# A change to a kernel

A Trainium2 kernel in raw Bass. Each change is traced through the code before it is run; then its result is given, and at the end why.

## The inputs

The reference program's inputs, by name, type and shape:

~~~text
x: float32 [2, 256, 128]
ctx_1024: float32 [2, 512, 128]
mask_BxS2_bf1: bool [2, 512]
mask_BxS2_bk0: bool [2, 512]
L0_attn_Wq: float32 [128, 128]
L0_attn_Aq: float32 [128, 8]
L0_attn_Bq: float32 [8, 128]
L0_attn_Wk: float32 [128, 128]
L0_attn_Ak: float32 [128, 8]
L0_attn_Bk: float32 [8, 128]
L0_attn_Wv: float32 [128, 128]
L0_attn_Av: float32 [128, 8]
L0_attn_Bv: float32 [8, 128]
L0_attn_Wp: float32 [128, 128]
L0_xattn_ln1_s: float32 [128]
L0_xattn_ln1_b: float32 [128]
L0_xattn_lnc_s: float32 [128]
L0_xattn_lnc_b: float32 [128]
L0_xattn_Wq: float32 [128, 1024]
L0_xattn_Wkv: float32 [128, 2048]
L0_xattn_null_kv: float32 [2, 64]
L0_xattn_Wo: float32 [1024, 128]
L0_xattn_lno_s: float32 [128]
L0_xattn_lno_b: float32 [128]
L0_ffn_gate_w: float32 [8, 128]
L0_ffn_balance_bias: float32 [8]
L0_ffn_w1: float32 [8, 256, 128]
L0_ffn_w2: float32 [8, 128, 256]
L1_attn_Wq: float32 [128, 128]
L1_attn_bq: float32 [128]
L1_attn_Wk: float32 [128, 128]
L1_attn_bk: float32 [128]
L1_attn_Wv: float32 [128, 128]
L1_attn_bv: float32 [128]
L1_attn_Wo: float32 [128, 128]
L1_attn_bo: float32 [128]
L1_xattn_Wq: float32 [128, 128]
L1_xattn_bq: float32 [128]
L1_xattn_Wk: float32 [128, 128]
L1_xattn_bk: float32 [128]
L1_xattn_Wv: float32 [128, 128]
L1_xattn_bv: float32 [128]
L1_xattn_Wo: float32 [128, 128]
L1_xattn_bo: float32 [128]
L1_ffn_gate_w: float32 [64, 128]
L1_ffn_gate_b: float32 [64]
L1_ffn_w1: float32 [64, 88, 128]
L1_ffn_w2: float32 [64, 128, 88]
L1_ffn_w3: float32 [64, 88, 128]
L1_ffn_ws1: float32 [176, 128]
L1_ffn_ws2: float32 [128, 176]
L1_ffn_ws3: float32 [176, 128]
~~~

## The kernel

This version passes the check below. Parts that the changes do not touch are left out, as marked.

~~~python
from contextlib import ExitStack
import numpy as np
import concourse.bass as bass
from concourse import mybir
P = 128
B, T, S2 = 2, 256, 512
N = B * T
NT = N // P
H = 16
DH = P // H
XC = 8
XD = 64
# ... lines 13 to 62 left out
def decoder(nc, x, ctx, mask_x0, mask_x1, consts, halfs, cols, rows, gate_rows, lora, w_a0, w_x0, wq_t_x0, wo_x0, null_kv,
            gate0, w_e0, w_a1, w_x1, w_out, gate1, w13_e1, w2_e1, ws13, ws2, out):
    with ExitStack() as stack:
# ... lines 66 to 69 left out
        ps = stack.enter_context(nc.psum_tensor("ps", [P, 8, 512], F32))
        PT_BANK, O_BANK, Y_BANK = 4, 6, 7
# ... lines 72 to 109 left out
        OT = sb("OT", [P, T])
# ... lines 111 to 121 left out
        RZ = sb("RZ", [P, T])
# ... lines 123 to 256 left out
        class att:
# ... lines 258 to 270 left out
            heads = sem("att_heads")
            inverse = sem("att_inverse")
            divided = sem("att_divided")
# ... lines 274 to 288 left out
        class x0:
            q_ps = sem("x0_q_ps")
# ... lines 291 to 302 left out
            inverse = sem("x0_inverse")
# ... lines 304 to 449 left out
        def _(pool):
# ... lines 451 to 486 left out
            for v in range(2 * UNITS):
# ... lines 488 to 490 left out
                pool.wait_ge(x0.inverse, v + 1)
                if v not in DVE_HEADS:
                    for q in range(2):
                        last = nc.gpsimd.tensor_scalar(SR[:, v % HR, q, 0:S2], SR[:, v % HR, q, 0:S2], XI[:, v % HR, q:q + 1],
                                                       None, ALU.mult)
                    last.then_inc(x0.probs, 1)
                nc.gpsimd.tensor_tensor(PNN[:, 2 * b:2 * b + 2, h:h + 1], SR[:, v % HR, :, S2:SW],
                                        XI[:, v % HR, :].unsqueeze(2), ALU.mult).then_inc(x0.null_p, 1)
# ... lines 499 to 539 left out
        def _(pe):
# ... lines 541 to 574 left out
                        pe.wait_ge(att.exps, 2 * g)
                    else:
                        pe.wait_ge(att.neg, g)
                for q in range(2):
                    for i in range(4):
                        rows = slice(32 * i, 32 * i + 32)
                        last = nc.tensor.matmul(ps[:, i, q * P:q * P + (q + 1) * P],
                                                QT[rows, b * T + q * P:b * T + (q + 1) * P],
                                                keys[rows, r, b * T:b * T + (q + 1) * P], start=True, stop=True)
                        if q == 1:
                            last.then_inc(att.scores, 1)
            def flip(g):
                for k in range(2):
                    pe.wait_ge(att.exps, 2 * g + k + 1)
                    if g and k and by_dve(g - 1):
                        pe.wait_ge(att.flip_dve, dve_flips(g))
                    elif g:
                        pe.wait_ge(att.flip_act, act_flips(g) - (k == 0 and not by_dve(g - 1)))
                    for j in range(2 if stage_of(g) == A1 else 3):
                        last = nc.tensor.transpose(ps[:, PT_BANK + k, j * P:(j + 1) * P],
                                                   SRA[:, g % RING_A, k, j * P:(j + 1) * P], ident)
                    last.then_inc(att.flipped, 1)
            def attend_two(g):
                stage, j, (b, _, r) = stage_of(g), seq_of(g), place_of(g)
# ... lines 599 to 605 stand in the diff
                                     skip_group_check=True)
                    pe.wait_ge(att.vm, j + 1)
                pe.wait_ge(att.flip_act, act_flips(g + 2))
                if by_dve(g + 1):
                    pe.wait_ge(att.flip_dve, dve_flips(g + 2))
                for first in (0, T):
                    for c in range(T // W if stage == A1 else 2):
                        for i in range(4):
                            if stage == A1:
                                span, probs, v = slice(c * W, (c + 1) * W), slice(c * W, (c + 1) * W), VM[:, r, 4 * b + c]
                            else:
                                span, probs = slice(c * P, T), slice(c * T, BLK if c else T)
                                v = VX[:, b, r, c] if stage == X1 else VM[:, r, 4 * b + 1 + c]
                            last = nc.tensor.matmul(
                                ps[32 * i:32 * i + 32, O_BANK, first + span.start:first + span.stop],
                                ones[:, int(stage == A1 and c == 0), r, :] if first else v[:, i, :],
                                PTA[:, (g + i // 2) % RING_A, i % 2, probs],
                                start=False, stop=False, skip_group_check=True)
                last.then_inc(att.heads, 2)
            def attention(steps, between, scored=0):
                for t in range(len(steps)):
                    g = step_units(steps, t)
                    if t >= scored and g is not None:
                        if stage_of(g) == A1:
                            score_a1(g)
                        elif g % 2 == 0:
                            score_two(g)
                    if step_units(steps, t - 2) is not None:
                        flip(steps[t - 2])
                    g = step_units(steps, t - 4)
                    if g is not None and g % 2 == 0:
# ... lines 637 to 647 stand in the diff
            def zeros_early(n):
                for _ in range(n):
                    nc.tensor.matmul(ps[:, 1, 0:P], zh[:], zh[:], start=True, stop=True)
            pe.wait_ge(const_ready, 1)
            zeros_early(14)
            pe.wait_ge(ld.lora, 16)
            for k in range(3):
                last = nc.tensor.matmul(ps[:, 0, k * P:(k + 1) * P], lora_sb[:, k, :], lora_sb[:, 3 + k, :],
                                        start=True, stop=True)
            last.then_inc(weff_ps, 1)
            zeros_early(12)
            pe.wait_ge(ld.x, 16)
            pe.wait_ge(ld.ident, 16)
            turn(X)
            zeros_early(6)
            pe.wait_ge(ld.consts, 16)
            pe.wait_ge(weff, 1)
            pe.wait_ge(turned_out, 1)
            def project_a0(b, q, k, v):
                part = XT[:, b * T:(b + 1) * T]
                if k is not None:
                    nc.tensor.matmul(k, wa0[:, 1, :], part, start=True, stop=True).then_inc(att.k_ps, 1)
                if q is not None:
                    nc.tensor.matmul(q, wa0[:, 0, :], part, start=True, stop=True).then_inc(att.q_ps, 1)
# ... lines 672 to 676 left out
            project_a0(0, ps[:, PT_BANK, 0:T], ps[:, O_BANK, 0:T], ps[:, Y_BANK, 0:T])
# ... lines 678 to 759 left out
                                         start=(c == 0), stop=False)
                    last = nc.tensor.matmul(ps[:, J_BANK, first + t * P:first + (t + 1) * P],
                                            PNT[:, b * T + t * P:b * T + (t + 1) * P], nvo[:], start=False, stop=True)
                last.then_inc(x0.out, 1)
            def logits(b):
                pe.wait_ge(ld.late, LATE)
                for t in range(2):
                    last = nc.tensor.matmul(ps[:, J_BANK, T + t * E0:T + (t + 1) * E0],
                                            XT[:, b * T + t * P:b * T + (t + 1) * P], g0w[:], start=True, stop=True)
                last.then_inc(e0.logits, 1)
            def between_a0(t):
                if t == 1:
                    pe.wait_ge(att.vm, 1)
                    null_weights()
                if t == 3:
                    pe.wait_ge(x0.nvo, 1)
                    project_a0(1, None, ps[:, Y_BANK, 0:T], ps[:, Y_BANK, T:2 * T])
                if t == 5:
                    pe.wait_ge(att.vm, 2)
                    pe.wait_ge(att.km, 8)
                    project_a0(1, ps[:, Y_BANK, 0:T], None, None)
                if t == 6:
                    pe.wait_ge(att.q, 2)
                    turn(CN[:, 0:4], nm.CN0)
# ... lines 784 to 806 stand in the diff
            attention(A0_STEPS, between_a0)
            pe.wait_ge(x0.q, 2)
# ... lines 809 to 815 stand in the diff
                        turn(XN, nm.PRE_1, J_BANK, (2, 3), T)
                    if u == 5:
                        null_scores(1, J_BANK, T)
                    if u == 10:
                        null_probs(0, T)
                    if u == 11:
                        pe.wait_ge(x0.out_copied, 1)
                    project_q(u + 2)
                if u == 15:
                    turn(X, nm.POST_0, J_BANK, (0, 1))
                if u >= 1:
                    x0_flip(2 * u - 2)
                if u + 1 < UNITS:
                    pe.wait_ge(x0.q, min(u + 3, UNITS))
                    if u == 4:
                        pe.wait_ge(turned_out, 5)
                    if u == 5:
                        pe.wait_ge(x0.sn, 2)
# ... lines 834 to 839 stand in the diff
                    if u == 2:
                        pe.wait_ge(att.resid, 2)
                    x0_attend(u - 2)
                if u + 1 < UNITS:
                    pe.wait_ge(x0.k, u + 2)
                    project_v(u + 1)
                if u == 10:
                    pe.wait_ge(x0.v, u + 2)
                    x0_out(0, 0)
            pe.wait_ge(turned_out, 6)
            logits(0)
            def hidden(n):
                b, e = n // E0, n % E0
                if n >= 2:
                    pe.wait_ge(e0.silu, n - 1)
                else:
                    pe.wait_ge(x0.neg, 2 * UNITS)
                for k in range(2):
                    last = nc.tensor.matmul(ps[:, n % 2, k * T:(k + 1) * T], e0w[:, e, 0, k * P:(k + 1) * P],
                                            XT[:, b * T:(b + 1) * T], start=True, stop=True)
                last.then_inc(e0.hidden, 1)
            def expert_out(n):
                e = n % E0
                pe.wait_ge(e0.silu, n + 1)
# ... lines 864 to 879 left out
            def window_queries(b):
                pe.wait_ge(turned_out, 9 + b)
                part = XTP[:, b, W:]
                nc.tensor.matmul(ps[:, Y_BANK, T:2 * T] if b else ps[:, O_BANK, 0:T], wa1[:, 1, :], part,
# ... lines 884 to 949 left out
                pe.wait_ge(turned_out, 11 + b)
                nc.tensor.matmul(ps[:, Y_BANK, T:2 * T], wx1[:, 0, :], XT[:, b * T:(b + 1) * T],
                                 start=True, stop=True).then_inc(att.q_ps, 1)
            def between_l1(t):
                if t == 0:
                    pe.wait_ge(e0.acc, 2 * E0)
                if t == 1:
                    for _ in range(4):
                        nc.tensor.matmul(ps[:, O_BANK, :], zh[:], hs[:, G_ONE:G_ONE + 512], start=True, stop=True,
                                         skip_group_check=True)
                if t == 2:
                    pe.wait_ge(att.vm, 3)
                    turn(X, nm.E0_1, Y_BANK, (2, 3))
                if t == 3:
                    window_queries(1)
                if t == 5:
                    pe.wait_ge(att.q, 4)
                    pe.wait_ge(att.km, 16)
                    window_values(1)
                if t == 7:
                    pe.wait_ge(att.vm, 4)
                    context(0)
                if t == 9:
# ... lines 973 to 999 stand in the diff
                for t in range(2):
                    tile = 2 * b + t
                    last = nc.tensor.matmul(ps[:, PT_BANK + b, t * E1:(t + 1) * E1], XT[:, tile * P:(tile + 1) * P], g1w[:],
                                            start=True, stop=True)
                last.then_inc(e1.logits, 1)
            def shared_hidden(b, parts):
                for k in parts:
                    last = nc.tensor.matmul(ps[0:F1, k, b * T:(b + 1) * T], ws13_sb[:, k, :], XT[:, b * T:(b + 1) * T],
                                            start=True, stop=True)
                if b and 3 in parts:
                    last.then_inc(e1.zh_ps, 1)
            def places(b):
                pe.wait_ge(e1.sel, ROUTE_STEPS * b + CHOSEN)
                for t in range(2):
                    tile = 2 * b + t
                    for j in range(tile + 1):
                        g = G_CUM if j == tile else G_ONE
                        last = nc.tensor.matmul(ps[:, PT_BANK + b, T + t * E1:T + (t + 1) * E1], hs[:, g:g + P], SELh[:, j, :],
                                                start=(j == 0), stop=(j == tile))
                last.then_inc(e1.count_ps, 1)
            def keep_busy(n):
                for _ in range(n):
                    nc.tensor.matmul(ps[:, O_BANK, :], zh[:], hs[:, G_ONE:G_ONE + 512], start=True, stop=True,
# ... lines 1023 to 1029 left out
            out_proj(5)
# ... lines 1031 to 1061 left out
            for t in range(NT):
                for k in range(2):
                    nc.tensor.matmul(ps[:, O_BANK, t * P:(t + 1) * P], ZH[:, k, t * P:(t + 1) * P], ws2_sb[:, k, :],
# ... lines 1065 to 1095 left out
            def scatter(t):
                pe.wait_ge(e1.ys, t + 1)
                for i in range(NT):
                    last = nc.tensor.matmul(ps[:, O_BANK, i * P:(i + 1) * P], PM[:, t % RING, i * P:(i + 1) * P],
# ... lines 1100 to 1116 left out
        def _(act):
# ... lines 1118 to 1193 left out
                last.then_inc(x0.exps, 1)
            def v_out(u, bank=6):
                act.wait_ge(x0.v_ps, u + 1)
                nc.scalar.copy(VC[:, u % 3].rearrange("p t d -> p (t d)"), ps[:, bank, :]).then_inc(x0.v, 1)
            def x0_flip_out(v):
                act.wait_ge(x0.flipped, 2 * v + 2)
                if v >= HR:
                    act.wait_ge(x0.heads, v // 2 - 1)
                nc.scalar.copy(TR[v % HR][:, 2:4, :].rearrange("p t q -> p (t q)"), ps[:, 5, :]).then_inc(x0.flip_act, 1)
            turn_out(1, XT[:], ps[:, Y_BANK, :])
            queries(0, ps[:, PT_BANK, 0:T])
            values(0, ps[:, Y_BANK, 0:T])
            def between_a0(t):
                if t == 1:
                    act.wait_ge(x0.nvo_ps, 1)
                    nc.scalar.copy(nvo[:], ps[0:H, Y_BANK, 0:P])
                    nc.scalar.copy(WN[:], ps[:, Y_BANK, P:P + H]).then_inc(x0.nvo, 1)
                if t == 4:
                    values(1, ps[:, Y_BANK, T:2 * T])
                if t == 6:
                    queries(1, ps[:, Y_BANK, 0:T])
                if t == 7 or t == 9:
                    k = (t - 7) // 2
                    act.wait_ge(ld.small, SMALL)
# ... lines 1218 to 1230 stand in the diff
            q_out(1, Y_BANK)
            for u in range(UNITS):
                if u + 2 < UNITS:
                    q_out(u + 2)
                if u == 4:
                    x0_queries(1, 5, ps[:, 6, T:2 * T])
                if u == 5:
                    null_scores(1, 6, T)
                if u == 10:
                    act.wait_ge(x0.pnt_ps, 1)
                    nc.scalar.copy(PNT[:, 0:T], ps[0:H, 6, T:2 * T]).then_inc(x0.pnt, 1)
                if u == 15:
                    turn_out(6, XT[:, 0:T], ps[:, 6, 0:T])
                if u >= 1:
                    x0_flip_out(2 * u - 2)
                x0_exps(2 * u)
                if u + 1 < UNITS:
                    k_out(u + 1)
                x0_exps(2 * u + 1)
                if u >= 1:
                    x0_flip_out(2 * u - 1)
                if u + 1 < UNITS:
                    v_out(u + 1)
                if u == 10:
# ... lines 1255 to 1273 left out
            turn_out(7, CT[:], ps[:, PT_BANK, :])
            act.wait_ge(x1m.mean_ps, 1)
            nc.scalar.copy(MC[:], ps[:, PT_BANK + 1, 0:B]).then_inc(x1m.mean, 1)
            for n in range(4, E0):
                silu(n)
            turn_out(8, XT[:, T:2 * T], ps[:, 6, 0:T])
            gates(1)
            for n in range(E0, 2 * E0):
                silu(n)
                if n == E0 + 3:
                    act.wait_ge(const_ready, 3)
                    turn_out(9, XTP[:, 0, W:], ps[:, Y_BANK, 0:T])
                if n == E0 + 5:
                    queries(2, ps[:, PT_BANK, 0:T])
                    values(2, ps[:, Y_BANK, :])
            nc.scalar.preload_act_table(ACT.Exp)
            def between_l1(t):
                if t == 2:
                    turn_out(10, XTP[:, 1, W:], ps[:, Y_BANK, 0:T])
                if t == 4:
                    queries(3, ps[:, Y_BANK, 0:T])
                if t == 6:
                    values(3, ps[:, Y_BANK, :])
                if t == 8:
# ... lines 1298 to 1312 stand in the diff
                act.wait_ge(e1.low, b + 1)
                for t in range(2):
                    tile = 2 * b + t
                    last = nc.scalar.activation(EX[:, tile, :], ps[:, PT_BANK + b, t * E1:(t + 1) * E1], ACT.Exp,
                                                bias=NMX[:, tile:tile + 1], accum_out=SX[:, tile:tile + 1])
                last.then_inc(e1.ex, 1)
            gate_exps(0)
            turn_out(14, XT[:, T:2 * T], ps[:, Y_BANK, 0:T])
            gate_exps(1)
            act.wait_ge(e1.zh_ps, 1)
            nc.scalar.activation(ZG[:], ps[0:F1, 0:2, :], ACT.Silu).then_inc(e1.z_silu, 1)
            for g in range(8):
                act.wait_ge(e1.gather_ps, g + 1)
                nc.scalar.copy(XBT[:, :, 8 * g:8 * g + 8].rearrange("p e s -> p s e"),
                               ps[:, gather_bank(g), :].rearrange("p (s e) -> p s e", s=8)).then_inc(e1.gather_act, 1)
            def turned_weights(t):
                act.wait_ge(e1.pw_t, t - FETCHED + 1)
                if t >= FETCHED + RING:
                    act.wait_ge(e1.added, t - FETCHED - RING + 1)
                nc.scalar.copy(PM[:, t % RING, :], ps[:, t % 2, :]).then_inc(e1.pm, 1)
            def expert_silu(t):
                act.wait_ge(e1.hidden, t + 1)
                if t >= HIDDEN:
                    act.wait_ge(e1.hg, t - HIDDEN + 1)
# ... lines 1337 to 1363 left out
        def _(dve):
# ... lines 1365 to 1378 left out
            def norm_apply(n, src, dst):
                dve.wait_ge(ln_rstd, n + 1)
                for t, s in enumerate(norm_slots(n)):
                    nc.vector.tensor_scalar(dst[:, t, :], src[:, t, :], mv[:, s, 0:1], rstd[:, s:s + 1],
                                            ALU.subtract, ALU.mult).then_inc(ln_done, 1)
            def lows(g):
# ... lines 1385 to 1398 left out
                        last = nc.vector.tensor_tensor_reduce(
                            out=SRA[:, slot, k, cols], in0=ps[:, bank + k, cols], in1=terms[:, cols],
                            scale=1.0, scalar=3e38, op0=ALU.add, op1=ALU.min,
                            accum_out=MN[:, slot, 2 * k + q:2 * k + q + 1])
                last.then_inc(att.neg, 1)
                dve.wait_ge(att.neg, g + 1)
                if stage == A0:
                    i = g % PAIRS_A
                    nc.vector.tensor_tensor(NM[:, slot, :], MN[:, slot, :], cs[:, C_SL + 4 * i:C_SL + 4 * i + 4],
                                            ALU.mult).then_inc(att.peak, 1)
                else:
                    nc.vector.tensor_scalar(NM[:, slot, :], MN[:, slot, :], peak_limit[:], None,
                                            ALU.min).then_inc(att.peak, 1)
            def flip_out(g):
                if g >= RING_A:
                    dve.wait_ge(att.heads, g - RING_A + 1)
                dve.wait_ge(att.flipped, 2 * g + 2)
                nc.vector.tensor_copy(PTA[:, g % RING_A, 1, :], ps[:, PT_BANK + 1, 0:BLK]).then_inc(att.flip_dve, 1)
            def attention(steps, between, seen=0):
                for t in range(len(steps)):
                    if t >= seen and steps[t] is not None:
                        lows(steps[t])
                    g = step_units(steps, t - 2)
# ... lines 1422 to 1432 stand in the diff
                if j >= B:
                    dve.wait_ge(att.based, j - B + 1)
                nc.vector.tensor_tensor(R[:, tiles], ps[:, Y_BANK, 0:T].rearrange("p (t d) -> p t d", t=2),
                                        (XB if j >= B else X)[:, tiles], ALU.add).then_inc(att.resid, 1)
                dve.wait_ge(att.resid, j + 1)
            def half(buffer, b):
                return buffer[:, 2 * b:2 * b + 2]
            def keys(j, src, bias):
                stage, b = j // B, j % B
                dve.wait_ge(att.k_ps, j + 1)
                for r in range(4):
                    dst, mask = (KX if stage == X1 else KM)[:, r, b * T:(b + 1) * T], cs[:, C_KM + r:C_KM + r + 1]
                    if bias is None:
                        nc.vector.tensor_scalar(dst, src, mask, None, ALU.mult).then_inc(att.km, 1)
                    else:
                        nc.vector.tensor_scalar(dst, src, bias, mask, ALU.add, ALU.mult).then_inc(att.km, 1)
            dve.wait_ge(weff_ps, 1)
            dve.wait_ge(ld.w_a0, 16)
            nc.vector.scalar_tensor_tensor(wa0[:], ps[:, 0, 0:3 * P].rearrange("p (k d) -> p k d", k=3), 2.0,
                                           wa0[:], ALU.mult, ALU.add).then_inc(weff, 1)
            dve.wait_ge(ld.consts, 16)
            keys(0, ps[:, O_BANK, 0:T], None)
            dve.wait_ge(ld.null, 32)
            nc.vector.tensor_scalar(nk2[:], cs[:, C_HALF:C_HALF + 2], nkv[:, 0:1], None, ALU.mult)
            nc.vector.tensor_scalar(nv16[:].rearrange("p c h -> p (c h)"), cs[:, C_NH:C_NH + XC * H], nkv[:, 1:2],
                                    None, ALU.mult).then_inc(x0.null_w, 1)
            def between_a0(t):
                if t == 1:
                    dve.wait_ge(ld.ctx, 16)
                    norm_stats(nm.CN0, C[:, 0:4], EPS_X)
                if t == 2:
                    norm_apply(nm.CN0, C[:, 0:4], CN[:, 0:4])
                if t == 4:
                    dve.wait_ge(att.vm, 2)
                    keys(1, ps[:, Y_BANK, 0:T], None)
                if t == 5:
                    norm_stats(nm.CN1, C[:, 4:8], EPS_X)
                if t == 6:
                    norm_apply(nm.CN1, C[:, 4:8], CN[:, 4:8])
                if t == 8:
# ... lines 1473 to 1489 stand in the diff
                b, h = u // XC, 2 * (u % XC) + k
                if v >= HR:
                    dve.wait_ge(x0.flipped, 2 * (v - HR) + 2)
                for q in range(2):
                    dve.wait_ge(x0.scores, 4 * u + 2 * q + k + 1)
                    last = nc.vector.tensor_tensor_reduce(out=SR[:, v % HR, q, 0:S2], in0=ps[:, 2 * k + q, :],
                                                          in1=negpad[:, b, :], scale=1.0,
                                                          scalar=SN[:, 2 * b + q, h:h + 1],
                                                          op0=ALU.add, op1=ALU.min, accum_out=XM[:, v % HR, q:q + 1])
                last.then_inc(x0.neg, 1)
            def inverse(v):
                dve.wait_ge(x0.exps, v + 1)
                if v >= HR:
                    dve.wait_ge(x0.null_p, v - HR + 1)
                nc.vector.reciprocal(XI[:, v % HR, :], XS[:, v % HR, :]).then_inc(x0.inverse, 1)
                if v in DVE_HEADS:
                    dve.wait_ge(x0.inverse, v + 1)
                    for q in range(2):
                        last = nc.vector.tensor_scalar(SR[:, v % HR, q, 0:S2], SR[:, v % HR, q, 0:S2], XI[:, v % HR, q:q + 1],
                                                       None, ALU.mult)
                    last.then_inc(x0.probs_dve, 1)
            def x0_flip_out(v):
                dve.wait_ge(x0.flipped, 2 * v + 1)
                if v >= HR:
                    dve.wait_ge(x0.heads, v // 2 - 1)
                nc.vector.tensor_copy(TR[v % HR][:, 0:2, :].rearrange("p t q -> p (t q)"), ps[:, 4, :]).then_inc(x0.flip_dve, 1)
            def attended_out(u):
                dve.wait_ge(x0.heads, u + 1)
                nc.vector.tensor_copy(attended(u), ps[:, 7, (u % 2) * T:(u % 2 + 1) * T]).then_inc(x0.oc, 1)
            def affine(b):
                dve.wait_ge(ln_done, normed(nm.OUT_1 if b else nm.OUT_0))
                nc.vector.tensor_tensor(half(R, b), half(XN, b), row[:, 0, :].unsqueeze(1).broadcast_to([P, 2, P]),
                                        ALU.mult).then_inc(x0.affine, 1)
                dve.wait_ge(x0.affine, 2 * b + 1)
                dve.wait_ge(x0.base, 1)
                nc.vector.tensor_tensor(half(R, b), half(R, b), half(XB, b), ALU.add).then_inc(x0.affine, 1)
                dve.wait_ge(x0.affine, 2 * b + 2)
            dve.wait_ge(x0.sn, 1)
            for u in range(UNITS):
                x0_lows(2 * u)
                if u >= 1:
                    x0_flip_out(2 * u - 2)
                x0_lows(2 * u + 1)
                inverse(2 * u)
                if u == 0:
                    resid(1)
                if u >= 1:
                    x0_flip_out(2 * u - 1)
                inverse(2 * u + 1)
                if u == 1:
                    norm_stats(nm.A0_1, half(R, 1), EPS_POST)
                if u == 2:
                    norm_apply(nm.A0_1, half(R, 1), half(X, 1))
                    norm_stats(nm.PRE_1, half(X, 1), EPS_X)
                if u == 3:
                    norm_apply(nm.PRE_1, half(X, 1), half(XN, 1))
                if u == 11:
                    dve.wait_ge(x0.out_copied, 1)
                    norm_stats(nm.OUT_0, half(XN, 0), EPS_X)
                if u == 12:
                    norm_apply(nm.OUT_0, half(XN, 0), half(XN, 0))
                    affine(0)
                    norm_stats(nm.POST_0, half(R, 0), EPS_POST)
                if u == 13:
                    norm_apply(nm.POST_0, half(R, 0), half(X, 0))
                if u >= 2:
# ... lines 1556 to 1569 left out
            def route(b):
# ... lines 1571 to 1574 left out
                then(nc.vector.reciprocal(gs, ez))
                nc.vector.tensor_tensor(gt, by_rival(gs), by_expert(gs), ALU.is_gt)
                then(nc.vector.tensor_tensor(eq, by_rival(gs), by_expert(gs), ALU.is_equal))
                then(nc.vector.tensor_tensor(eq.rearrange("p t a b -> p t (a b)"), eq.rearrange("p t a b -> p t (a b)"),
                                             cs[:, C_LT:C_ROW].unsqueeze(1).broadcast_to([P, 2, E0 * E0]), ALU.mult))
                then(nc.vector.tensor_tensor(gt, gt, eq, ALU.add))
                then(nc.vector.tensor_reduce(rk, gt, AX, ALU.add))
                then(nc.vector.scalar_tensor_tensor(sg, rk, K0 - 0.5, gs, ALU.is_lt, ALU.mult))
                then(nc.vector.tensor_reduce(sm, sg, AX, ALU.add))
                then(nc.vector.tensor_scalar(sm, sm, 1e-6, None, ALU.add))
                then(nc.vector.reciprocal(iv, sm))
                then(nc.vector.tensor_tensor(half(comb0, b), sg, iv.unsqueeze(2).broadcast_to([P, 2, E0]), ALU.mult))
            def accumulate(n):
# ... lines 1588 to 1591 left out
                for t in range(2):
                    tile = 2 * b + t
                    last = nc.vector.scalar_tensor_tensor(R[:, tile, :], ps[:, 2 + n % 2, t * P:(t + 1) * P],
                                                          comb0[:, tile, e:e + 1], (R if e else X)[:, tile, :],
                                                          ALU.mult, ALU.add)
# ... lines 1597 to 1616 left out
            nc.vector.tensor_scalar(scaled_bq[:, 0:1], vec[:, 4:5], -DH ** -0.5, None, ALU.mult)
            nc.vector.tensor_scalar(scaled_bq[:, 1:2], vec[:, 7:8], -DH ** -0.5, None, ALU.mult).then_inc(x1m.bias, 1)
            dve.wait_ge(x1m.flag, 1)
            nc.vector.tensor_scalar(peak_limit[:], all_out[:], BIG * 1e6, 1e20, ALU.mult, ALU.add).then_inc(x1m.flag, 1)
            nc.vector.tensor_scalar(keep[:], all_out[:], -1.0, 1.0, ALU.mult, ALU.add).then_inc(x1m.flag, 1)
            accumulate(4)
            dve.wait_ge(x1m.value_ps, 1)
            nc.vector.tensor_scalar(MVB[:], ps[:, PT_BANK + 1, B:2 * B], all_out[:], vec[:, 9:10], ALU.mult,
# ... lines 1625 to 1627 left out
            nc.vector.tensor_scalar(wout[:, 2], wout[:, 2], keep[:], None, ALU.mult).then_inc(x1m.kept, 1)
# ... lines 1629 to 1639 left out
            for n in range(E0, 2 * E0):
                if n == 2 * E0 - 1:
                    lows(L1_STEPS[0])
                accumulate(n)
                if n == E0 + 1:
                    nc.vector.tensor_scalar(negrel[:], cs[:, C_REL:C_REL + BLK].unsqueeze(1).broadcast_to([P, B, BLK]),
                                            1e20, BIG, ALU.is_ge, ALU.mult).then_inc(x1m.rel, 1)
                if n == E0 + 2:
                    dve.wait_ge(x1m.rel, 1)
                    nc.vector.scalar_tensor_tensor(negrel[:, :, 0:P], shown[:, :, 0:P], BIG, negrel[:, :, 0:P],
                                                   ALU.mult, ALU.add)
                    nc.vector.scalar_tensor_tensor(negrel[:, :, P:BLK], shown, BIG, negrel[:, :, P:BLK],
                                                   ALU.mult, ALU.add).then_inc(x1m.rel, 1)
                if n == E0 + 5:
                    keys(2, ps[:, O_BANK, 0:T], vec[:, 5:6])
            dve.wait_ge(e0.acc, 2 * E0)
            norm_stats(nm.E0_1, half(R, 1), EPS_POST)
            def between_l1(t):
                if t == 0:
                    norm_apply(nm.E0_1, half(R, 1), half(X, 1))
                if t == 4:
                    dve.wait_ge(att.q, 4)
                    keys(3, ps[:, Y_BANK, T:2 * T], vec[:, 5:6])
                if t == 8:
                    dve.wait_ge(att.vm, 5)
                    keys(4, ps[:, Y_BANK, 0:T], vec[:, 8:9])
                if t == 10:
# ... lines 1667 to 1680 stand in the diff
                    dve.wait_ge(x1m.rel, 2)
                    dve.wait_ge(x1m.flag, 3)
            attention(L1_STEPS, between_l1, 1)
            chosen = [0]
            def then1(ins):
                chosen[0] += 1
                ins.then_inc(e1.sel, 1)
                dve.wait_ge(e1.sel, chosen[0])
            def each(a):
                return a.unsqueeze(2).broadcast_to([P, 2, E1])
            def gate_peak(b):
                dve.wait_ge(e1.logits, b + 1)
                then1(nc.vector.tensor_reduce(half(MX, b), ps[:, PT_BANK + b, 0:2 * E1].rearrange("p (t e) -> p t e", t=2),
                                              AX, ALU.max))
                nc.vector.tensor_scalar(half(NMX, b), half(MX, b), -1.0, None, ALU.mult).then_inc(e1.low, 1)
            def two_parts(b):
                dve.wait_ge(ln_done, normed(nm.X1_1 if b else nm.X1_0))
                nc.vector.tensor_copy(half(XH, b), half(X, b)).then_inc(e1.parts, 1)
                dve.wait_ge(e1.parts, 2 * b + 1)
                nc.vector.tensor_tensor(half(XL, b), half(X, b), half(XH, b), ALU.subtract).then_inc(e1.parts, 1)
            def gate_scores(b):
                dve.wait_ge(e1.ex, b + 1)
                then1(nc.vector.reciprocal(half(MX, b), half(SX, b)))
                then1(nc.vector.tensor_tensor(half(SC, b), half(EX, b), each(half(MX, b)), ALU.mult))
                nc.vector.memset(half(SB, b)[:, :, E1:], MARK)
                then1(nc.vector.tensor_tensor(half(SB, b)[:, :, 0:E1], half(SC, b),
                                              grow[:, E0:].unsqueeze(1).broadcast_to([P, 2, E1]), ALU.add))
                for t in (2 * b, 2 * b + 1):
                    last = nc.vector.max(T8[:, t, :], SB[:, t, 0:E1])
                then1(last)
            def choose(b):
                then1(nc.vector.memset(half(T8, b)[:, :, K1:], MARK))
                for t in (2 * b, 2 * b + 1):
                    last = nc.vector.match_replace(out=RP[:, t, :], in_to_replace=T8[:, t, :], in_values=SB[:, t, :],
                                                   imm_value=-MARK)
                then1(last)
                then1(nc.vector.tensor_tensor(half(SEL, b), half(RP, b)[:, :, 0:E1], half(SB, b)[:, :, 0:E1], ALU.is_lt))
                then1(nc.vector.tensor_copy(half(SELh, b), half(SEL, b)))
                assert chosen[0] == ROUTE_STEPS * b + CHOSEN, chosen
                then1(nc.vector.tensor_tensor(half(WT, b), half(SEL, b), half(SC, b), ALU.mult))
            def queue(b):
                dve.wait_ge(e1.count_ps, b + 1)
# ... lines 1723 to 1729 stand in the diff
            norm_stats(nm.X1_1, half(R, 1), EPS_POST)
            norm_apply(nm.X1_1, half(R, 1), half(X, 1))
            choose(0)
            gate_peak(1)
            two_parts(1)
            gate_scores(1)
            choose(1)
            queue(0)
            queue(1)
            dve.wait_ge(e1.queue, 2)
            dve.wait_ge(ld.late, LATE)
            for g in range(8):
                slots = hs[:, G_SLOT + 8 * E1 * g:G_SLOT + 8 * E1 * (g + 1)].rearrange("p (s e) -> p s e", e=E1)
                for tiles in ((0, 2), (2, 4)) if g == 0 else ((0, 4),):
                    first, end = tiles
                    nc.vector.tensor_tensor(PH[:, first:end, 8 * g:8 * g + 8],
                                            slots.unsqueeze(1).broadcast_to([P, end - first, 8, E1]),
                                            QS[:, first:end].unsqueeze(2).broadcast_to([P, end - first, 8, E1]),
                                            ALU.is_equal).then_inc(e1.onehot, 1)
                if g == 3:
                    dve.wait_ge(e1.z_silu, 1)
                    nc.vector.tensor_tensor(ZH[:], ZG[:], ps[0:F1, 2:4, :], ALU.mult).then_inc(e1.z_mult, 1)
            ranked = [0]
            def then2(ins):
                ranked[0] += 1
                ins.then_inc(e1.ranked, 1)
            def ranks():
                ones = hs[:, G_ONE:G_ONE + FETCH_E]
                for t in range(NT):
                    last = nc.vector.tensor_tensor_scan(RANK[:, t, :], ones, SEL[:, t, 0:FETCH_E], 0.0, ALU.mult, ALU.add)
# ... lines 1760 to 1763 left out
                then2(nc.vector.tensor_tensor(RANKED, RANK, SEL[:, :, 0:FETCH_E], ALU.mult))
                then2(nc.vector.scalar_tensor_tensor(ROW_V, QS[:, :, 0:FETCH_E], CAP + 0.5, ROW_E, ALU.is_lt, ALU.mult))
            def of_rank(dst, src, chosen):
                for i in chosen:
                    last = nc.vector.scalar_tensor_tensor(dst[:, :, i, :], RANKED, float(i + 1), src, ALU.is_equal, ALU.mult)
# ... lines 1769 to 1803 left out
            def weights(t):
                if t >= FETCHED + 2:
                    dve.wait_ge(e1.pw_t, t - FETCHED - 1)
                nc.vector.tensor_tensor(PW[:, t % 2].rearrange("p t (e s) -> p t e s", e=2),
                                        PH[:, :, :, 2 * t:2 * t + 2].rearrange("p t s e -> p t e s"),
                                        WT[:, :, 2 * t:2 * t + 2].unsqueeze(3).broadcast_to([P, NT, 2, CAP]),
                                        ALU.mult).then_inc(e1.pw, 1)
            def gated(t):
# ... lines 1812 to 1815 left out
                nc.vector.tensor_tensor(HG[:, t % HIDDEN, :], GG[:, t % HIDDEN, :],
                                        ps[0:F1, hidden_bank(t), 2 * CAP:4 * CAP], ALU.mult).then_inc(e1.hg, 1)
            BLENDS = {7: (0, 1), 8: (2, 3), 9: (4, 5), 11: (6, 7, 8), 12: (9, 10, 11), 14: (12, 13, 14), 15: (15, 16, 17)}
            def blend(j):
# ... lines 1820 to 1824 left out
                nc.vector.scalar_tensor_tensor(R[:, tile, :], FETCH[:, j, :], w_k[:, j:j + 1], (R if i else X)[:, tile, :],
                                               ALU.mult, ALU.add).then_inc(e1.blended, 1)
# ... lines 1827 to 1839 left out
            def scattered_too(b):
                nc.vector.tensor_tensor(half(R, b), ps[:, O_BANK, b * T:(b + 1) * T].rearrange("p (t d) -> p t d", t=2),
# ... lines 1842 to 1906 left out
~~~

## The check

Each version is built for the chip and then run in the instruction-level simulator with its race detector on. The run must end, and the outputs must be finite and agree with the reference within bounds. A version can fail by a data race, a semaphore race, a deadlock, NaN or inf, wrong values, a read of memory that it has not written, or a refusal by the build. The simulator fills memory that was never written with NaN and refuses most reads of bytes that still belong to an earlier tile.

## Change 1, to the kernel above

~~~diff
--- before.py
+++ after.py
@@ -599,7 +599,7 @@
                 if g % PAIRS_A == 0:
                     pe.wait_ge(const_ready, 3)
                     if j:
-                        pe.wait_ge(att.divided, j)
+                        pe.wait_ge(att.divided, 2 * j)
                     if stage != X1:
                         pe.wait_ge(att.km, 4 * j + 4)
                     nc.tensor.matmul(ps[:, O_BANK, :], zh[:], hs[:, G_ONE:G_ONE + 512], start=True, stop=False,
@@ -637,11 +637,11 @@
                         attend_two(g)
                     between(t)
             def out_proj(j):
-                pe.wait_ge(att.divided, j + 1)
                 pe.wait_ge(ld.late, LATE)
                 if j // B == X1:
                     pe.wait_ge(x1m.kept, 1)
                 for t in range(2):
+                    pe.wait_ge(att.divided, 2 * j + t + 1)
                     last = nc.tensor.matmul(ps[:, Y_BANK, t * P:(t + 1) * P], OT[:, t * P:(t + 1) * P], wout[:, j // B, :],
                                             start=True, stop=True)
                 last.then_inc(att.y, 1)
@@ -784,23 +784,23 @@
                 if t == 8:
                     pe.wait_ge(turned_out, 2)
                     turn(CN[:, 4:8], nm.CN1)
-                if t == 11:
+                if t == 12:
                     pe.wait_ge(turned_out, 3)
                     out_proj(0)
-                if t == 12:
+                if t == 13:
                     pe.wait_ge(att.resid, 1)
                     project_k(0, Y_BANK)
-                if t == 13:
+                if t == 14:
                     pe.wait_ge(x0.k, 1)
                     project_v(0, Y_BANK)
-                if t == 14:
+                if t == 15:
                     pe.wait_ge(x0.v, 1)
                     turn(XN, nm.PRE_0, tiles=(0, 1))
-                if t == 15:
+                if t == 16:
                     pe.wait_ge(turned_out, 4)
                     null_scores(0, Y_BANK, 0)
                     project_q(0, Y_BANK, T)
-                if t == 16:
+                if t == 17:
                     pe.wait_ge(x0.q, 1)
                     pe.wait_ge(x0.sn, 1)
                     project_q(1, Y_BANK)
@@ -809,7 +809,7 @@
             for u in range(UNITS):
                 x0_score(u)
                 if u == 0:
-                    out_proj(1)
+                    pe.wait_ge(att.divided, 4)
                 pe.wait_ge(x0.v, u + 1)
                 if u + 2 < UNITS:
                     if u == 4:
@@ -834,6 +834,8 @@
                     if u == 10:
                         pe.wait_ge(x0.pnt, 1)
                     project_k(u + 1)
+                if u == 0:
+                    out_proj(1)
                 if u >= 1:
                     x0_flip(2 * u - 1)
                 if u >= 2:
@@ -973,27 +975,27 @@
                     pe.wait_ge(att.vm, 5)
                     pe.wait_ge(att.km, 20)
                     context(1)
-                if t == 11:
+                if t == 12:
                     pe.wait_ge(att.vm, 6)
                     pe.wait_ge(att.km, 24)
                     out_proj(2)
-                if t == 13:
+                if t == 14:
                     pe.wait_ge(att.resid, 3)
                     turn(X, nm.A1_0, Y_BANK, (0, 1))
-                if t == 14:
+                if t == 15:
                     queries(0)
-                if t == 19:
+                if t == 20:
                     pe.wait_ge(att.q, 5)
                     out_proj(3)
-                if t == 21:
+                if t == 22:
                     pe.wait_ge(att.resid, 4)
                     turn(X, nm.A1_1, Y_BANK, (2, 3))
-                if t == 22:
+                if t == 23:
                     queries(1)
-                if t == 29:
+                if t == 30:
                     pe.wait_ge(att.q, 6)
                     out_proj(4)
-                if t == 32:
+                if t == 33:
                     pe.wait_ge(att.resid, 5)
                     turn(X, nm.X1_0, Y_BANK, (0, 1))
             def gate_logits(b):
@@ -1218,13 +1220,13 @@
                     act.wait_ge(turned, k + 2)
                     nc.scalar.activation(CNT[:, k * S2:(k + 1) * S2], ps[:, Y_BANK, :], ACT.Identity, bias=vec[:, 3:4],
                                          scale=vec[:, 2:3]).then_inc(turned_out, 1)
-                if t == 13:
+                if t == 14:
                     k_out(0, Y_BANK)
-                if t == 14:
+                if t == 15:
                     v_out(0, Y_BANK)
-                if t == 15:
+                if t == 16:
                     x0_queries(0, 4, ps[:, Y_BANK, 0:T])
-                if t == 16:
+                if t == 17:
                     q_out(0, Y_BANK, T)
                     null_scores(0, Y_BANK, 0)
             attention(A0_STEPS, between_a0)
@@ -1298,15 +1300,15 @@
                     values(4, ps[:, Y_BANK, T:2 * T])
                 if t == 10:
                     values(5, ps[:, Y_BANK, T:2 * T])
-                if t == 13:
+                if t == 14:
                     turn_out(11, XT[:, 0:T], ps[:, Y_BANK, 0:T])
-                if t == 15:
+                if t == 16:
                     queries(4, ps[:, Y_BANK, T:2 * T])
-                if t == 22:
+                if t == 23:
                     turn_out(12, XT[:, T:2 * T], ps[:, Y_BANK, 0:T])
-                if t == 23:
+                if t == 24:
                     queries(5, ps[:, Y_BANK, T:2 * T])
-                if t == 33:
+                if t == 34:
                     turn_out(13, XT[:, 0:T], ps[:, Y_BANK, 0:T])
             attention(L1_STEPS, between_l1)
             def gate_exps(b):
@@ -1422,11 +1424,13 @@
                     if g is not None and by_dve(g):
                         flip_out(g)
                     between(t)
-            def divided(j):
+            def inverted(j, q):
                 dve.wait_ge(att.heads, PAIRS_A * (j + 1))
-                nc.vector.reciprocal(RZ[:], ps[:, O_BANK, T:2 * T]).then_inc(att.inverse, 1)
-                dve.wait_ge(att.inverse, j + 1)
-                nc.vector.tensor_tensor(OT[:], RZ[:], ps[:, O_BANK, 0:T], ALU.mult).then_inc(att.divided, 1)
+                nc.vector.reciprocal(RZ[:, q * P:(q + 1) * P], ps[:, O_BANK, T + q * P:T + (q + 1) * P]).then_inc(att.inverse, 1)
+            def divided(j, q):
+                dve.wait_ge(att.inverse, 2 * j + q + 1)
+                nc.vector.tensor_tensor(OT[:, q * P:(q + 1) * P], RZ[:, q * P:(q + 1) * P], ps[:, O_BANK, q * P:(q + 1) * P],
+                                        ALU.mult).then_inc(att.divided, 1)
             def resid(j):
                 tiles = slice(2 * (j % B), 2 * (j % B) + 2)
                 dve.wait_ge(att.y, j + 1)
@@ -1473,17 +1477,23 @@
                     dve.wait_ge(ld.small, SMALL)
                     nc.vector.tensor_scalar(negpad[:], maskb[:, 0], -BIG, BIG, ALU.mult, ALU.add).then_inc(x0.negpad, 1)
                 if t == 10:
-                    divided(0)
+                    inverted(0, 0)
                 if t == 11:
+                    inverted(0, 1)
+                    divided(0, 0)
+                    divided(0, 1)
+                if t == 12:
                     resid(0)
                     norm_stats(nm.A0_0, half(R, 0), EPS_POST)
-                if t == 12:
+                if t == 13:
                     norm_apply(nm.A0_0, half(R, 0), half(X, 0))
                     norm_stats(nm.PRE_0, half(X, 0), EPS_X)
-                if t == 13:
+                if t == 14:
                     norm_apply(nm.PRE_0, half(X, 0), half(XN, 0))
             attention(A0_STEPS, between_a0)
-            divided(1)
+            for q in range(2):
+                inverted(1, q)
+                divided(1, q)
             dve.wait_ge(x0.negpad, 1)
             def x0_lows(v):
                 u, k = v // 2, v % 2
@@ -1667,14 +1677,18 @@
                     dve.wait_ge(att.vm, 6)
                     keys(5, ps[:, Y_BANK, 0:T], vec[:, 8:9])
                 if t in (10, 18, 28):
-                    divided((t - 2) // 8 + 1)
+                    inverted((t - 2) // 8 + 1, 0)
                 if t in (11, 19, 29):
-                    j = (t - 3) // 8 + 1
+                    inverted((t - 3) // 8 + 1, 1)
+                    divided((t - 3) // 8 + 1, 0)
+                    divided((t - 3) // 8 + 1, 1)
+                if t in (12, 20, 30):
+                    j = (t - 4) // 8 + 1
                     n, b = (nm.A1_0, nm.A1_1, nm.X1_0)[j - 2], j % B
                     resid(j)
                     norm_stats(n, half(R, b), EPS_POST)
-                if t in (12, 20, 30):
-                    j = (t - 4) // 8 + 1
+                if t in (13, 21, 31):
+                    j = (t - 5) // 8 + 1
                     n, b = (nm.A1_0, nm.A1_1, nm.X1_0)[j - 2], j % B
                     norm_apply(n, half(R, b), half(X, b))
                 if t == 17:
@@ -1723,7 +1737,9 @@
                 nc.vector.tensor_tensor(half(QS, b), ps[:, PT_BANK + b, T:T + 2 * E1].rearrange("p (t e) -> p t e", t=2),
                                         half(SEL, b), ALU.mult).then_inc(e1.queue, 1)
             gate_peak(0)
-            divided(5)
+            for q in range(2):
+                inverted(5, q)
+                divided(5, q)
             two_parts(0)
             gate_scores(0)
             resid(5)
~~~

### Trace

1. The hunks in the diff's order.
- `attend_two`: the first unit of a sequence waits for `att.divided >= 2 * j` (was `j`) before it zeroes O_BANK (bank 6).
- `out_proj`: the wait moves into the loop as `2 * j + t + 1`. It reads `OT` and writes Y_BANK (bank 7).
- PE `between_a0`: blocks 11..16 become 12..17.
- PE u loop: at u == 0 a wait `att.divided >= 4` replaces `out_proj(1)`, which moves behind `project_k(1)`.
- PE `between_l1`: 11, 13, 14, 19, 21, 22, 29, 32 become one later.
- ACT `between_a0` 13..16 become 14..17; ACT `between_l1` 13, 15, 22, 23, 33 become one later.
- DVE: `divided(j)` is split into `inverted(j, q)` and `divided(j, q)` on halves of `RZ`, `OT` and O_BANK. A0 uses 10, 11, 12, 13, 14; L1 uses 10/18/28, 11/19/29, 12/20/30, 13/21/31. The last calls, for 1 and 5, are loops over q.

2. Counts. Each sequence now adds 2 to `att.inverse` and 2 to `att.divided`. For j = 0: `inverted(0, 0)` gives 1, `inverted(0, 1)` gives 2; the divides wait for 1 and 2. For j = 1: `inverted(1, 0)` gives 3 and `divided(1, 0)` waits for 2+0+1 = 3; then 4 and 4. For j = 5: 11 and 12. `divided(j, q)` leaves `att.divided` at 2j+q+1, which is exactly what `out_proj` waits for at t = q. All increments come from DVE in queue order, so no wait can be met by a foreign increment. The read of `RZ` after its write on the same engine carries its wait, as the Trainium skill's VectorE page requires.

3. Slices. q = 0 reads O_BANK columns T..T+127 and 0..127; q = 1 reads T+128..T+255 and 128..255. These are T = 256 wide in all, so both halves of `RZ` and `OT` are covered. The tensor_tensor has one PSUM input, `ps[:, O_BANK, ...]`, and one SBUF input, which is legal. The matmul at t reads `OT[:, t * P:(t + 1) * P]`, the half just released, while DVE may still write the other half: disjoint bytes.

4. Could PE overwrite O_BANK between `inverted(0, 0)` at t = 10 and the divides at 11? PE attends g = 6 at t = 10 (`step_units(steps, t - 4)`), bringing `att.heads` to 8 = PAIRS_A. The next attend is g = 8 at t = 12, j = 1, waiting for `att.divided >= 2`, which needs both halves divided, so every O_BANK read is finished. In L1, j = 3 waits for 6, j = 4 for 8, j = 5 for 10: all earlier halves. The other side of the bank is held by `dve.wait_ge(att.heads, PAIRS_A * (j + 1))`, so the bank pair is ordered both ways. The collision the skill's PSUM page warns about does not arise here.

5. Does the later divide close a cycle? PE at t = 12 blocks on DVE's t = 11 body. DVE at 11 needs scores of unit 11 (PE issued them by step 11) and, if by DVE, flip 9 (PE step 11). Neither is behind PE step 12's attend. The `resid(0)` at DVE t = 12 needs `att.y` 1 from PE t = 12. Ahead of that PE does score 12, flip 10 and attend 8, which need DVE's lows of 11 and flips through 9, all in DVE step 11 or before. PE t = 13 waits for `att.resid` 1, from DVE 12. No cycle.

6. Same test at the other sequences. L1, j = 3: last attend at t = 18, inverses at 18 and 19, divides 19, `out_proj(3)` at 20, `resid` at DVE 20, norm at 21, turn at PE 22, `turn_out(12)` at ACT 23, `queries(1)` at PE 23, `queries(5)` at ACT 24. j = 4: the interval 18 to 28 shows a pause of two steps, so X1 units start at step 18 and those of sequence 5 at step 26. Their queries are ready at ACT 16 and 24, both before use. The first attend of sequence 5 at t = 30 waits for 10, reached by DVE at 29, ahead of `out_proj(4)` in the same PE step.

7. Is there a step 17 in A0 and 34 in L1? The pair g = 14 is attended when t - 4 = 14, so A0 runs at least to t = 18. In L1, the last pair of sequence 5 starts at step 32 and is attended at 36. Both moved blocks are reached. With steps present, the ACT and PE chain in A0 holds: `project_v` at PE 14 waits for `x0.k` from ACT 14. ACT needs units whose scores and flips PE issued earlier, in step 14 or before. PE 15 waits for `x0.v` (ACT 15), PE 16 for `turned_out` 4 (ACT 16), PE 17 for `x0.q` 1 and `x0.sn` 1 (ACT 17). ACT 17 may need flip 15, which PE issues at step 17 before `between`.

8. Y_BANK. `out_proj(0)` still has `turned_out >= 3` in front; `project_k(0, Y_BANK)` waits for `att.resid` 1. In L1, `values(5)` (ACT 10) and `keys(5)` (DVE 10) read bank 7, and PE waits for `att.vm` 6 and `att.km` 24 before `out_proj(2)`. `out_proj(3)` waits for `att.q` 5, `out_proj(4)` for `att.q` 6. The turns at 14, 22 and 33 wait for `att.resid` 3, 4 and 5. Each reader is closed before the next writer.

9. The moved `out_proj(1)`. At u = 0 PE runs `x0_score(0)`, the wait for 4, `x0.v` 1, `project_q(2)`, `x0.q` 3, `project_k(1)`, then `out_proj(1)`. Was the old wait inside `out_proj(1)` also protecting bank 6, which the projections take over (`v_out` reads bank 6 by default)? Yes, and `pe.wait_ge(att.divided, 4)` in its place keeps that. Bank 7 was last read by `q_out(1, Y_BANK)`, closed by `pe.wait_ge(x0.q, 2)` before the loop. The next writer of bank 7 is `x0_attend(0)` at u = 2, behind `att.resid` 2.

10. Cycle at u = 0? DVE: lows 0, lows 1, inverse 0, then `resid(1)` waiting for `att.y` 2. ACT: `q_out(2)`, exps 0, `k_out(1)`, exps 1. `out_proj(1)` waits only on `x0.q` 3, which is ACT's first action, and on divides DVE has already issued. PE then waits for `x0.k` 2; ACT's `k_out(1)` needs exps 0, fed by lows 0. None waits for `resid(1)`. It closes.

11. `OT` reuse. `divided(1, 0)` writes `OT` after `resid(0)` waited for `att.y` 1, the completion of `out_proj(0)`'s last matmul. Likewise `divided(2, ·)` follows `resid(1)`, and so on; `resid(4)` at 30 precedes the divides of 5.

12. The end. `divided(5, ·)` and `out_proj(5)` keep their places. The lines just before `out_proj(5)` are left out, so a `keep_busy` there writing O_BANK cannot be checked; after it, PE has waited for 12 and all O_BANK reads are finished. Any other use of `att.divided` in omitted lines cannot be seen either.

13. Weighing. No printed line gives a fault. The riskiest new access is the reuse of bank 6 by the projections at u = 0 with `out_proj(1)` moved away, closed by `pe.wait_ge(att.divided, 4)`. Next is the split read of O_BANK over two steps, closed by `pe.wait_ge(att.divided, 2 * j)`. The forecast is a pass.

Verdict before the run: it passes the check (chance of passing: 89 in 100).

### Result

The version passed the check. It also gave the right result on a Trainium2 chip.

## Why change 1 passed

A near version failed with a data race:

~~~text
PsumBankConflict: PSUM bank conflict (core 0): DVE READ(ps) and the earlier PE WRITE(ps) both use PSUM bank 6, partitions 0-31, and nothing orders them: the earlier instruction is PE instruction #379 and engine DVE is only synchronized with PE instructions through #374.
Prior Instruction I-1087 :  PE Matmult wait:S[weights_in_2]>=16 out=[dt.float32@ps_set+3072:[[4096, 128], [1, 256]]] in=[dt.float32@XT_set:[[512, 128], [1, 256]], dt.float32@x0ring_set+768:[[1536, 128], [1, 128]]] start_tensor_calc=True stop_tensor_calc=True tile_size=(128, 128) tile_position=(0, 0)  update:S[x0_q_ps]++1
[cut]
~~~

From that version to this one:

~~~diff
--- before.py
+++ after.py
@@ -809,4 +809,6 @@
             for u in range(UNITS):
                 x0_score(u)
+                if u == 0:
+                    pe.wait_ge(att.divided, 4)
                 pe.wait_ge(x0.v, u + 1)
                 if u + 2 < UNITS:
@@ -1490,6 +1492,7 @@
                     norm_apply(nm.PRE_0, half(X, 0), half(XN, 0))
             attention(A0_STEPS, between_a0)
-            inverted(1, 0)
-            inverted(1, 1)
+            for q in range(2):
+                inverted(1, q)
+                divided(1, q)
             dve.wait_ge(x0.negpad, 1)
             def x0_lows(v):
@@ -1535,7 +1538,4 @@
             for u in range(UNITS):
                 x0_lows(2 * u)
-                if u == 0:
-                    divided(1, 0)
-                    divided(1, 1)
                 if u >= 1:
                     x0_flip_out(2 * u - 2)
~~~

The change could most easily have broken at bank 6 in the first trip of the u loop. `out_proj(1)` used to stand right after `x0_score(0)`. Its wait for the divide also held back `project_q(2)`, which writes bank 6 while DVE reads `ps[:, O_BANK, ...]` for sequence 1. Now `out_proj(1)` stands behind `project_k(1)`, so its waits come too late for that write. `pe.wait_ge(att.divided, 4)` takes over the duty. The count is 2 increments per sequence, so 4 means that both divides of sequence 1 are complete, and with them both reciprocals that they wait for.

The near version lacks that wait. Its message names a PE Matmult that updates `x0_q_ps` and writes `ps_set+3072`, which is 6 × 512, bank 6, against an unordered DVE READ of the same bank. The DVE instruction is not named; it is likely one of the sequence 1 reciprocals or divides. The near version also had both divides inside the u loop after `x0_lows(2 * u)`; here they stand before it. The wait supplies the order PE needs.

The rule comes from the message and from the Trainium skill's PSUM page: two engines on one bank and quadrant need an order.

The trace in hindsight. The forecast was right. Step 9 decided it: it asked whether the old wait also protected bank 6 and closed with the replacement wait, the very line the near version lacks. Step 10 is false in "`out_proj(1)` waits only on `x0.q` 3": the function also has `pe.wait_ge(ld.late, LATE)`. That waits for loads, so the absence of a cycle with `resid(1)` stands. Steps 6 and 7 rest on `L1_STEPS`, left out: that the pause of two steps puts the X1 units at step 18 is inferred from the 18 to 28 interval. Steps 4 and 7 take `PAIRS_A` as 8 and the A0 length as inferred. Step 12 left open the lines before `out_proj(5)` and other uses of `att.divided`; the simulator run settles these for the checker, and the chip result was right.

To carry over. When a block that contains a wait is moved later on its queue, list every access between the old and new place that the wait also ordered, especially writes to a PSUM bank another engine still reads, and check that a wait with the new count remains in front of the first of them.
